# A change to a kernel

A Trainium2 kernel in raw Bass. Each change is traced through the code before it is run; then its result is given, and at the end why.

## The inputs

From the reference program:

~~~python
kernel_name = 'mk_adj_preln_d4_adj_r2_848ea0'
~~~

The reference program's inputs, by name, type and shape:

~~~text
x: float32 [64, 128, 384]
adj: float32 [64, 128, 128]
L0_gnn_Wq: float32 [384, 384]
L0_gnn_bq: float32 [384]
L0_gnn_Wk: float32 [384, 384]
L0_gnn_bk: float32 [384]
L0_gnn_Wv: float32 [384, 384]
L0_gnn_bv: float32 [384]
L0_gnn_beta: float32 []
L1_gnn_W_left: float32 [384, 384]
L1_gnn_b_left: float32 [384]
L1_gnn_W_self: float32 [384, 384]
L1_gnn_b_self: float32 [384]
L1_gnn_W_right: float32 [384, 384]
L1_gnn_b_right: float32 [384]
L1_gnn_gamma: float32 [384]
L1_gnn_beta: float32 [384]
L2_gnn_Wl: float32 [2, 384, 384]
L2_gnn_bl: float32 [2, 384]
L2_gnn_Ws: float32 [2, 384, 384]
L2_gnn_bs: float32 [2, 384]
L2_gnn_Wr: float32 [2, 384, 384]
L2_gnn_br: float32 [2, 384]
L2_gnn_ln_w: float32 [2, 384]
L2_gnn_ln_b: float32 [2, 384]
L3_gnn_Wq: float32 [384, 384]
L3_gnn_Wk: float32 [384, 384]
L3_gnn_Wv: float32 [384, 384]
L3_gnn_bv: float32 [384]
L3_gnn_Wo: float32 [384, 384]
L3_gnn_bo: float32 [384]
~~~

## The kernel

This version passes the check below. Parts that the changes do not touch are left out, as marked.

~~~python
from contextlib import ExitStack
import numpy as np
import concourse.bass as bass
from concourse import mybir
F32 = mybir.dt.float32
F16 = mybir.dt.float16
I32 = mybir.dt.int32
ALU = mybir.AluOpType
ACT = mybir.ActivationFunctionType
AX = mybir.AxisListType
G = 64
P = 128
D = 384
C = D // P
H = 12
HD = D // H
HC = P // HD
VW = HD + 2
EPS_PRE = 1e-5
# ... lines 20 to 25 stand in the diff
    return slice(c * P, (c + 1) * P)
class Turn:
    def __init__(self, eng, phase, t, values=None):
        self.eng, self.phase, self.t, self.values = eng, phase, t, values
# ... lines 30 to 38 left out
    def done(self, k=0, each=1, base=None):
        base = self.phase.base if base is None else base
        return self._value(self._affine(self.t, each, each * (k + 1 + base)))
    def graph(self, k=0):
        return self._value(self.phase.graph_of(self._affine(self.t, 1, k)))
    def graph_done(self, k=0, base=0):
        return self._value(self._affine(self.phase.graph_of(self._affine(self.t, 1, k)), 1, 1 + base))
    def kind(self, k=0):
        return self.phase.kind_of(self._affine(self.t, 1, k))
    def has(self, k):
        return not isinstance(self.t, int) or 0 <= self.t + k < self.phase.tasks
    def slot(self, k=0):
        return (self.t + k) % 2 if isinstance(self.t, int) else (self.t[1] + k) % 2
class Phase:
    tasks = G
    def __init__(self, base=0, first=2, after=0):
        self.base, self.first, self.after = base, first, after
# ... lines 56 to 59 left out
    def run(self, eng, step):
# ... lines 61 to 66 left out
        for t in range(self.tasks - 2, self.tasks + self.after):
            step(Turn(eng, self, t))
class TwoLayerPhase(Phase):
    tasks = 2 * G
    def kind_of(self, t):
        if isinstance(t, int):
            return "first" if t == 0 or (t % 2 and t < self.tasks - 1) else "second"
        return "first" if t[1] % 2 else "second"
# ... lines 75 to 81 stand in the diff
            step(Turn(eng, self, t))
        with eng.Fori(2, G - 1) as i:
# ... lines 84 to 90 stand in the diff
        return
    eng.wait_ge(sem, value)
def three_products(pe, out, stat, move, first=True, last=True):
    pe.matmul(out, stat[0], move[0], start=first, stop=False)
    pe.matmul(out, stat[0], move[1], start=False, stop=False)
    return pe.matmul(out, stat[1], move[0], start=False, stop=last)
def build(nc, ins, out):
    with ExitStack() as ctx:
        def sb(stack, name, shape, dt=F32):
            return stack.enter_context(nc.sbuf_tensor(name, shape, dt))
# ... lines 101 to 108 left out
        raw_bias = sb(ctx, "raw_bias", [P, 10, D])
        ident = sb(ctx, "identity", [P, P])
        beside = sb(ctx, "right_of_left_of_diagonal", [P, 2, P])
        minus_half = sb(ctx, "minus_half", [P, 1])
        ones16 = sb(ctx, "ones16", [P, P], F16)
        adj_tile = sb(ctx, "adj_tile", [P, 2, P])
# ... lines 115 to 118 left out
        scale = sb(ctx, "weight_scale", [P, 4])
        unscale = sb(ctx, "weight_unscale", [P, 4])
# ... lines 121 to 124 left out
        def wait_apart(eng, *awaited):
            eng.wait_ge(tables_ready, 1)
            for semaphore, value in awaited:
                wait(eng, semaphore, value)
        def load_weights(sp, matrices, biases):
            for k, name in enumerate(matrices):
                src = name if not isinstance(name, str) else ins[name]
                sp.dma_start(raw[:, k], src.rearrange("(c p) n -> p c n", p=P)).then_inc(weights_loaded, 16)
            for k, name in enumerate(biases):
                src = name if not isinstance(name, str) else ins[name]
                if len(src.shape) == 0 or src.shape[-1] == 1:
                    sp.dma_start(raw_bias[:, k, 0:1], src.partition_broadcast(P)).then_inc(weights_loaded, 16)
# ... lines 137 to 143 stand in the diff
            n_prepared, n_turned, n_split = prepared["phases"], prepared["turned"], prepared["split"]
            prepared["phases"] += 1
            group_of = {k: g for g, (ms, _) in enumerate(groups) for k in ms}
            work = [(k, c) for k in sorted(group_of) for c in range(C)]
# ... lines 148 to 151 left out
            with nc.Block() as block:
                if load:
                    @block.sync
                    def _(sp):
                        load_weights(sp, *load)
                @block.gpsimd
                def _(pool):
                    if tables:
                        made = sem("tables_made")
                        pool.memset(ident[:, :], 0.0).then_inc(made, 1)
# ... lines 162 to 169 left out
                        pool.affine_select(out=beside[:, 1, :], in_=beside[:, 1, :], compare_op=ALU.is_gt, fill=0.0,
                                           base=0, pattern=[[1, P]], channel_multiplier=-1).then_inc(tables_ready, 1)
# ... lines 172 to 174 left out
                def _(dve):
                    def link(ins_):
                        prepared["chain"] += 1
                        ins_.then_inc(dve_chain, 1)
                        dve.wait_ge(dve_chain, prepared["chain"])
                    link(dve.memset(amax[:, :, :], 0.0))
                    dve.wait_ge(weights_loaded, weights_asked[0] if not load else 16 * (len(load[0]) + len(load[1])))
                    last = None
                    for g, (ms, bs) in enumerate(groups):
                        for n, k in enumerate(ms):
                            last = dve.tensor_reduce(amax[:, g, n:n + 1], raw[:, k], AX.XY, ALU.max,
                                                     apply_absolute_value=True)
                        for n, k in enumerate(bs):
                            last = dve.tensor_reduce(amax[:, g, len(ms) + n:len(ms) + n + 1], raw_bias[:, k], AX.X,
# ... lines 189 to 192 left out
                    link(dve.tensor_scalar(pow2[:, :].bitcast(I32), gall[:, :].bitcast(I32), EXPONENT, None,
                                           ALU.bitwise_and))
                    link(dve.tensor_scalar(pow2[:, :], pow2[:, :], 2.0 ** -60, None, ALU.max))
                    link(dve.reciprocal(scale[:, :], pow2[:, :]))
# ... lines 197 to 206 stand in the diff
                        g = group_of[k]
                        dve.scalar_tensor_tensor(out=w_lo[:, k, c], in0=src, scalar=scale[:, g:g + 1],
                                                 in1=w_hi[:, k, c], op0=ALU.mult, op1=ALU.subtract).then_inc(lo_ready, 1)
                    if extra:
                        extra(dve, link)
                @block.scalar
                def _(act):
                    act.wait_ge(scaled, n_prepared + 1)
                    for n, (k, c) in enumerate(work):
# ... lines 216 to 219 left out
                        act.activation(w_hi[:, k, c], src, ACT.Copy, scale=scale[:, g:g + 1]).then_inc(hi_ready, 1)
                if transposed:
                    @block.tensor
                    def _(pe):
# ... lines 224 to 231 left out
        def attention(tag, w_hi, w_lo, last_layer, next_load, bias_rows=None, v_bias=None, minus_beta=None, out_bias=None):
            with ExitStack() as s:
                h = sb(s, f"{tag}_h", [P, D])
                hT = [sb(s, f"{tag}_hT_{a}", [P, 2, D], F16) for a in ("hi", "lo")]
                qT = [sb(s, f"{tag}_qT_{a}", [P, D], F16) for a in ("hi", "lo")]
                kT = [sb(s, f"{tag}_kT_{a}", [P, D], F16) for a in ("hi", "lo")]
                v = [sb(s, f"{tag}_v_{a}", [P, 2, H, VW], F16) for a in ("hi", "lo")]
# ... lines 239 to 242 left out
                pT = [sb(s, f"{tag}_pT_{a}", [P, H, P], F16) for a in ("hi", "lo")]
# ... lines 244 to 254 left out
                    oT = [sb(s, f"{tag}_oT_{a}", [P, D], F16) for a in ("hi", "lo")]
# ... lines 256 to 295 left out
                with nc.Block() as block:
# ... lines 297 to 307 left out
                            sp.dma_start(adj_tile[:, n_.slot(k), :], ins["adj"][n_.graph(k)]).then_inc(adj_loaded, 16)
# ... lines 309 to 338 left out
                        def add_to_x(n_, k):
                            wait(pool, attended_ready, n_.done(k))
                            wait(pool, x_done, n_.done(k - 1))
                            pool.tensor_tensor(xsum[:, :], attended[:, :], v_bias[:, :], ALU.add).then_inc(xsum_ready, 1)
                            wait_apart(pool, (xsum_ready, n_.done(k)))
                            g = n_.graph(k)
                            pool.tensor_tensor(x[:, g, :], x[:, g, :], xsum[:, :], ALU.add).then_inc(x_done, 1)
# ... lines 346 to 377 left out
                        def turned_hi(n_, k):
                            wait(act, v_psum, n_.done(k - 2))
                            wait(act, hT_psum, n_.done(k))
                            act.activation(hT[0][:, n_.slot(k), :], hT_bank[:, 0:D], ACT.Copy).then_inc(hT_hi, 1)
# ... lines 382 to 441 left out
                        def stats(n_, k):
                            if not last_layer:
                                wait_apart(dve, (x_loaded, n_.done(k, 16)))
                            dve.bn_stats(bn[:, :], x[:, n_.graph(k), :]).then_inc(stats_done, 1)
                        def mean_var(n_, k):
                            wait_apart(dve, (stats_done, n_.done(k)))
                            dve.bn_aggr(mv[:, :], bn[:, :]).then_inc(mean_ready, 1)
                        def var_eps(n_, k):
                            wait(dve, ln_ready, n_.done(k - 1))
                            wait(dve, mean_ready, n_.done(k))
                            dve.tensor_scalar(ve[:, 0:1], mv[:, 1:2], EPS_PRE, None, ALU.add)
                            dve.tensor_scalar(ve[:, 1:2], mv[:, 0:1], -1.0, None, ALU.mult).then_inc(var_ready, 1)
# ... lines 454 to 466 left out
                        def turned_lo(n_, k):
                            wait(dve, hT_hi, n_.done(k))
                            dve.tensor_tensor(hT[1][:, n_.slot(k), :], hT_bank[:, 0:D], hT[0][:, n_.slot(k), :],
                                              ALU.subtract).then_inc(hT_lo, 1)
# ... lines 471 to 592 left out
                    def _(pe):
                        pe.wait_ge(tables_ready, 1)
                        pe.wait_ge(setup, setups)
                        def turn_h(n_, k):
                            wait(pe, hT_lo, n_.done(k - 1))
                            if last_layer:
                                wait(pe, result_ready, n_.done(k - 4, base=0))
                            wait(pe, h_ready, n_.done(k))
                            for c in range(C):
                                mm = pe.transpose(hT_bank[:, c128(c)], h[:, c128(c)], ident[:, :])
                            mm.then_inc(hT_psum, 1)
# ... lines 604 to 613 left out
                        def project_v(n_, k):
                            wait(pe, v_lo, n_.done(k - 1))
                            if last_layer:
                                wait(pe, oT_lo, n_.done(k - 2, base=0))
# ... lines 618 to 621 left out
                        def score(n_):
# ... lines 623 to 629 left out
                            mm.then_inc(s_psum, 1)
# ... lines 631 to 651 left out
                        def project_out(n_, k):
                            wait(pe, oT_lo, n_.done(k, base=0))
# ... lines 654 to 659 left out
                        def step(n_):
# ... lines 661 to 675 left out
                            if n_.has(0):
                                wait(pe, max_ready[C - 1], n_.done())
# ... lines 678 to 687 left out
                                wait(pe, attended_ready, n_.done(-2))
                                attend(n_, -1)
                        phase.run(pe, step)
# ... lines 691 to 711 stand in the diff
                sides = sb(s, f"{tag}_sides", [P, 2, P])
                sidesv = [sb(s, f"{tag}_sides_{a}", [P, 2, P], F16) for a in ("hi", "lo")]
                cx = sb(s, f"{tag}_ctx", [P, D])
                o = sb(s, f"{tag}_o", [P, D])
                og = sb(s, f"{tag}_og", [P, D])
                ob = sb(s, f"{tag}_ob", [P, D])
                bn = sb(s, f"{tag}_bn", [P, 6])
                mv = sb(s, f"{tag}_mean_var", [P, 2])
                ve = sb(s, f"{tag}_var_eps", [P, 2])
# ... lines 721 to 738 stand in the diff
                group = {"only": 0, "first": 0, "second": 1}
                def hTs(n_, k, c):
                    return hT[0][:, n_.slot(k), c128(c)], hT[1][:, n_.slot(k), c128(c)]
                with nc.Block() as block:
                    @block.sync
# ... lines 744 to 752 stand in the diff
                        pool.wait_ge(tables_ready, 1)
                        def norm(n_, k):
                            wait(pool, d["var_ready"], n_.graph_done(k, graph_base))
                            wait(pool, d["h_ready"], n_.graph_done(k, graph_base - 1))
                            pool.tensor_tensor(ln[:, 0:1], ve[:, 0:1], minus_half[:, :], ALU.pow).then_inc(d["rstd_ready"], 1)
                            wait(pool, d["rstd_ready"], n_.graph_done(k, graph_base))
# ... lines 759 to 780 stand in the diff
                                if n_.kind(k - 1) == "first":
# ... lines 782 to 808 stand in the diff
                        act.wait_ge(tables_ready, 1)
                        def normed(n_, k):
                            wait_apart(act, (d["ln_ready"], n_.graph_done(k, graph_base)), (d["hT_psum"], n_.done(k - 1)))
                            act.activation(h[:, :], x[:, n_.graph(k), :], ACT.Relu, bias=ln[:, 1:2],
                                           scale=ln[:, 0:1]).then_inc(d["h_ready"], 1)
                        def turned_hi(n_, k):
# ... lines 815 to 827 stand in the diff
                            act.activation(o[:, :], cx[:, :], ACT.Identity, bias=cln[:, 1:2],
                                           scale=cln[:, 0:1]).then_inc(d["o_ready"], 1)
                        def second_input(n_, k):
                            wait(act, d["tail_ready"], n_.done(k))
                            wait(act, d["hT_psum"], n_.done(k + 1))
                            act.activation(h2[:, :], ob[:, :], ACT.Relu).then_inc(d["h2_ready"], 1)
                        def step(n_):
                            if isinstance(n_.t, int) and n_.t == 0:
# ... lines 836 to 862 stand in the diff
                            dve.tensor_scalar(ve[:, 1:2], mv[:, 0:1], -1.0, None, ALU.mult).then_inc(d["var_ready"], 1)
                        def turned_lo(n_, k):
                            wait(dve, d["hT_hi"], n_.done(k))
                            dve.tensor_tensor(hT[1][:, n_.slot(k), :], hT_bank[:, 0:D], hT[0][:, n_.slot(k), :],
                                              ALU.subtract).then_inc(d["hT_lo"], 1)
                        def row_max(n_):
                            wait(dve, d["u_psum"], n_.done())
                            dve.tensor_reduce(nraw[:, :], u_bank[:, 0:P], AX.X, ALU.max, negate=True).then_inc(d["rmax_ready"], 1)
                            wait(dve, d["rmax_ready"], n_.done())
                            dve.tensor_scalar(nmax[:, :], nraw[:, :], scalev, None, ALU.mult).then_inc(d["nmax_ready"], 1)
                        def mask(n_):
                            wait(dve, d["adj_loaded"], n_.done(0, 16))
# ... lines 875 to 945 stand in the diff
                        def turn_h(n_, k):
                            if n_.kind(k) == "second":
                                wait(pe, d["h2_ready"], n_.graph_done(k))
                                src = h2
                            else:
                                wait(pe, d["h_ready"], n_.graph_done(k, graph_base))
# ... lines 952 to 955 left out
                        def similarity(n_):
                            wait(pe, d["hT_lo"], n_.done())
                            for c in range(C):
                                mm = three_products(pe, u_bank[:, 0:P], hTs(n_, 0, c), hTs(n_, 0, c),
                                                    first=c == 0, last=c == C - 1)
# ... lines 961 to 991 stand in the diff
              ["L1_gnn_b_left", "L1_gnn_b_self", "L1_gnn_b_right", "L1_gnn_gamma", "L1_gnn_beta"])
        L2 = ([ins[f"L2_gnn_W{w}"][n] for n in (0, 1) for w in "lsr"],
              [ins[f"L2_gnn_{b}"][n] for n in (0, 1) for b in ("bl", "bs", "br", "ln_w", "ln_b")])
        L3 = (["L3_gnn_Wq", "L3_gnn_Wk", "L3_gnn_Wv", "L3_gnn_Wo"], ["L3_gnn_bv", "L3_gnn_bo"])
# ... lines 996 to 1037 stand in the diff
            bvT = sb(s, "L3_bvT", [P, C, P])
            bvT16 = [sb(s, f"L3_bvT_{a}", [P, C, P], F16) for a in ("hi", "lo")]
            prepare("W3", w_hi, w_lo, [([0], []), ([1], []), ([2], []), ([3], [])], True)
            turned, split, summed = sem("bv_turned"), sem("bv_split"), sem("bv_summed")
            with nc.Block() as block:
                @block.tensor
                def _(pe):
# ... lines 1045 to 1053 left out
                def _(dve):
# ... lines 1055 to 1058 left out
                    dve.tensor_tensor(bvT16[1][:, :, :], turned_bv, bvT16[0][:, :, :], ALU.subtract).then_inc(split, 1)
# ... lines 1060 to 1082 left out
~~~

## The check

Each version is built for the chip and then run in the instruction-level simulator with its race detector on. The run must end, and the outputs must be finite and agree with the reference within bounds. A version can fail by a data race, a semaphore race, a deadlock, NaN or inf, wrong values, a read of memory that it has not written, or a refusal by the build. The simulator fills memory that was never written with NaN and refuses most reads of bytes that still belong to an earlier tile.

## Change 1, to the kernel above

~~~diff
--- before.py
+++ after.py
@@ -20,6 +20,7 @@
 EPS_LN = 1e-12
 MASKED = -9e15
 LOWEST = -3.4e38
+SMALLEST = 1e-37
 EXPONENT = 0x7F800000
 TOP = 8.0
 def c128(c):
@@ -75,7 +76,6 @@
     def graph_of(self, t):
         if isinstance(t, int):
             return t // 2 + t % 2 if self.kind_of(t) == "first" else (t - 1) // 2 if t % 2 else t // 2 - 1
-        assert t[0] == 2
         return (1, (t[1] + 1) // 2) if t[1] % 2 else (1, t[1] // 2 - 1)
     def run(self, eng, step):
         for t in (0, 1, 2):
@@ -84,7 +84,7 @@
             values = {"i": i}
             step(Turn(eng, self, (2, -1), values))
             step(Turn(eng, self, (2, 0), values))
-        for t in (self.tasks - 3, self.tasks - 2, self.tasks - 1):
+        for t in range(self.tasks - 3, self.tasks + self.after):
             step(Turn(eng, self, t))
 def wait(eng, sem, value):
     if isinstance(value, int) and value <= 0:
@@ -137,7 +137,15 @@
                 else:
                     sp.dma_start(raw_bias[:, k], src.partition_broadcast(P)).then_inc(weights_loaded, 16)
             weights_asked[0] += 16 * (len(matrices) + len(biases))
-        def prepare(tag, w_hi, w_lo, groups, transposed, scaled_biases=(), extra=None, load=None, tables=False):
+        def split_bias_rows(dve, link, rows, high, low, biases):
+            dve.memset(rows[:, :, :], 0.0)
+            for n, (k, g) in enumerate(biases):
+                link(dve.tensor_scalar(high[:, :], raw_bias[:, k], scale[:, g:g + 1], None, ALU.mult))
+                link(dve.scalar_tensor_tensor(out=low[:, :], in0=raw_bias[:, k], scalar=scale[:, g:g + 1],
+                                              in1=high[:, :], op0=ALU.mult, op1=ALU.subtract))
+                dve.tensor_copy(rows[0:1, n, :], high[0:1, :])
+                link(dve.tensor_copy(rows[32:33, n, :], low[32:33, :]))
+        def prepare(tag, w_hi, w_lo, groups, transposed, extra=None, load=None, tables=False):
             reduced, scaled, dve_chain = sem("w_amax"), sem("w_scaled"), sem("w_chain")
             all_max = sem("w_all_max")
             turned, hi_ready, lo_ready = sem("w_turned"), sem("w_hi"), sem("w_lo")
@@ -197,10 +205,6 @@
                     dve.tensor_scalar(scale[:, :], scale[:, :], TOP, None, ALU.mult)
                     dve.tensor_scalar(unscale[:, :], pow2[:, :], 1.0 / TOP, None, ALU.mult).then_inc(scaled, 1)
                     dve.wait_ge(scaled, n_prepared + 1)
-                    for k, g, dst in scaled_biases:
-                        last = dve.tensor_scalar(dst, raw_bias[:, k], scale[:, g:g + 1], None, ALU.mult)
-                    if scaled_biases:
-                        link(last)
                     for n, (k, c) in enumerate(work):
                         dve.wait_ge(hi_ready, n_split + n + 1)
                         src = banks[n % 6][:, 0:D] if transposed else raw[:, k, c]
@@ -691,21 +695,19 @@
         d = {}
         for name in ("adj_loaded", "stats_done", "mean_ready", "var_ready", "rstd_ready", "ln_ready", "h_ready", "h2_ready",
                      "hT_psum", "hT_hi", "hT_lo", "u_psum", "rmax_ready", "nmax_ready", "p_ready", "e_ready", "diag_ready",
-                     "den_ready", "recip_ready", "row_ready", "row2_ready",
-                     "l_psum", "l_sum", "l_hi", "l_lo", "r_psum", "r_sum", "r_hi", "r_lo", "s_psum", "s_sum",
+                     "den_ready", "scaled_den_ready", "eps_ready",
+                     "l_psum", "l_hi", "l_lo", "r_psum", "r_hi", "r_lo", "s_psum", "own_ready",
                      "eT_psum", "a_sum", "a_hi", "a_lo", "c_psum", "ctx_ready", "cstats_done", "cmean_ready", "cvar_ready",
-                     "crstd_ready", "cscale_ready", "cln_ready", "o_ready", "gained", "tail_ready", "x_done"):
+                     "crstd_ready", "cln_ready", "o_ready", "gained", "tail_ready", "x_done"):
             d[name] = None
-        def directed(tag, phase, graph_base, w_hi, w_lo, tables, next_load):
+        def directed(tag, phase, graph_base, w_hi, w_lo, bias_rows, tables, next_load):
             with ExitStack() as s:
                 h = sb(s, f"{tag}_h", [P, D])
                 h2 = sb(s, f"{tag}_h2", [P, D])
                 hT = [sb(s, f"{tag}_hT_{a}", [P, 2, D], F16) for a in ("hi", "lo")]
-                left = sb(s, f"{tag}_left", [P, D])
-                right = sb(s, f"{tag}_right", [P, D])
-                own = sb(s, f"{tag}_own", [P, D])
                 leftv = [sb(s, f"{tag}_left_{a}", [P, D], F16) for a in ("hi", "lo")]
                 rightv = [sb(s, f"{tag}_right_{a}", [P, D], F16) for a in ("hi", "lo")]
+                own = sb(s, f"{tag}_own_weighted", [P, D])
                 e = sb(s, f"{tag}_e", [P, P])
                 em = sb(s, f"{tag}_e_masked", [P, P])
                 junk = sb(s, f"{tag}_junk", [P, P])
@@ -721,18 +723,16 @@
                 ln = sb(s, f"{tag}_ln_scale_bias", [P, 2])
                 cbn = sb(s, f"{tag}_cbn", [P, 6])
                 cmv = sb(s, f"{tag}_cmean_var", [P, 2])
-                cve = sb(s, f"{tag}_cvar_eps", [P, 2, 2])
-                crstd = sb(s, f"{tag}_crstd", [P, 1])
+                cve = sb(s, f"{tag}_cvar_eps", [P, 2])
                 cln = sb(s, f"{tag}_cln_scale_bias", [P, 2])
                 nraw = sb(s, f"{tag}_nraw", [P, 1])
                 nmax = sb(s, f"{tag}_nmax", [P, 1])
                 zsum = sb(s, f"{tag}_zsum", [P, 1])
                 tsum = sb(s, f"{tag}_tsum", [P, 1])
-                diag = sb(s, f"{tag}_diag", [P, 2])
+                diag = sb(s, f"{tag}_diag", [P, 1])
                 den = sb(s, f"{tag}_den", [P, 1])
-                recip = sb(s, f"{tag}_recip", [P, 1])
-                row = sb(s, f"{tag}_row", [P, 2])
-                row2 = sb(s, f"{tag}_row2", [P, 1])
+                scaled_den = sb(s, f"{tag}_scaled_den", [P, 1])
+                eps = sb(s, f"{tag}_eps", [P, 1])
                 scalev = float(D) ** -0.5
                 hT_bank, u_bank, l_bank, r_bank, e_bank, s_bank, c_bank = banks[0:7]
                 W = {"only": 0, "first": 0, "second": 3}
@@ -744,9 +744,10 @@
                     def _(sp):
                         load_weights(sp, *next_load)
                         def step(n_):
-                            before, read = n_.done(-1, 16), n_.done(-2)
-                            wait_apart(sp, (d["adj_loaded"], before), (d["e_ready"], read))
-                            sp.dma_start(adj_tile[:, n_.slot(), :], ins["adj"][n_.graph()]).then_inc(d["adj_loaded"], 16)
+                            if n_.has(0):
+                                before, read = n_.done(-1, 16), n_.done(-2)
+                                wait_apart(sp, (d["adj_loaded"], before), (d["e_ready"], read))
+                                sp.dma_start(adj_tile[:, n_.slot(), :], ins["adj"][n_.graph()]).then_inc(d["adj_loaded"], 16)
                         phase.run(sp, step)
                     @block.gpsimd
                     def _(pool):
@@ -759,22 +760,18 @@
                             pool.tensor_tensor(ln[:, 1:2], ve[:, 1:2], ln[:, 0:1], ALU.mult).then_inc(d["ln_ready"], 1)
                         def ctx_norm(n_, k):
                             wait(pool, d["cvar_ready"], n_.done(k))
-                            wait(pool, d["cscale_ready"], n_.done(k - 1))
-                            pool.tensor_tensor(crstd[:, :], cve[:, n_.slot(k), 0:1], minus_half[:, :], ALU.pow)\
-                                .then_inc(d["crstd_ready"], 1)
+                            wait(pool, d["o_ready"], n_.done(k - 1))
+                            pool.tensor_tensor(cln[:, 0:1], cve[:, 0:1], minus_half[:, :], ALU.pow).then_inc(d["crstd_ready"], 1)
                             wait(pool, d["crstd_ready"], n_.done(k))
-                            wait(pool, d["o_ready"], n_.done(k - 1))
-                            pool.tensor_tensor(cln[:, 0:1], row[:, n_.slot(k):n_.slot(k) + 1], crstd[:, :], ALU.mult)\
-                                .then_inc(d["cscale_ready"], 1)
-                            wait(pool, d["cscale_ready"], n_.done(k))
-                            pool.tensor_tensor(cln[:, 1:2], cve[:, n_.slot(k), 1:2], cln[:, 0:1], ALU.mult).then_inc(d["cln_ready"], 1)
-                        def low(n_, hi_sem, lo_sem, full, pair):
-                            wait(pool, hi_sem, n_.done())
-                            pool.tensor_tensor(pair[1], full, pair[0], ALU.subtract).then_inc(lo_sem, 1)
+                            pool.tensor_tensor(cln[:, 1:2], cve[:, 1:2], cln[:, 0:1], ALU.mult).then_inc(d["cln_ready"], 1)
+                        def sides_lo(n_):
+                            wait(pool, d["a_hi"], n_.done())
+                            pool.tensor_tensor(sidesv[1][:, :, :], sides[:, :, :], sidesv[0][:, :, :],
+                                               ALU.subtract).then_inc(d["a_lo"], 1)
                         def gain(n_, k):
                             wait(pool, d["o_ready"], n_.done(k))
                             wait(pool, d["tail_ready"], n_.done(k - 1))
-                            pool.tensor_tensor(og[:, :], o[:, :], tables[n_.kind(k)][3], ALU.mult).then_inc(d["gained"], 1)
+                            pool.tensor_tensor(og[:, :], o[:, :], tables[n_.kind(k)][0], ALU.mult).then_inc(d["gained"], 1)
                         def offset(n_, k):
                             wait(pool, d["gained"], n_.done(k))
                             if n_.has(k - 1):
@@ -782,27 +779,21 @@
                                     wait(pool, d["h2_ready"], n_.graph_done(k - 1))
                                 else:
                                     wait(pool, d["x_done"], n_.graph_done(k - 1, graph_base))
-                            pool.tensor_tensor(ob[:, :], og[:, :], tables[n_.kind(k)][4], ALU.add).then_inc(d["tail_ready"], 1)
+                            pool.tensor_tensor(ob[:, :], og[:, :], tables[n_.kind(k)][1], ALU.add).then_inc(d["tail_ready"], 1)
                         def step(n_):
                             if isinstance(n_.t, int) and n_.t == 0:
                                 norm(n_, 0)
                                 norm(n_, 1)
                             if n_.has(-1):
                                 ctx_norm(n_, -1)
-                            low(n_, d["l_hi"], d["l_lo"], left[:, :], (leftv[0][:, :], leftv[1][:, :]))
+                            if n_.has(0):
+                                sides_lo(n_)
                             if n_.has(-1):
                                 gain(n_, -1)
-                            low(n_, d["a_hi"], d["a_lo"], sides[:, :, :], (sidesv[0][:, :, :], sidesv[1][:, :, :]))
-                            if n_.has(-1):
                                 offset(n_, -1)
-                            low(n_, d["r_hi"], d["r_lo"], right[:, :], (rightv[0][:, :], rightv[1][:, :]))
                             if n_.has(2) and n_.kind(2) != "second":
                                 norm(n_, 2)
                         phase.run(pool, step)
-                        end = Turn(pool, phase, phase.tasks)
-                        ctx_norm(end, -1)
-                        gain(end, -1)
-                        offset(end, -1)
                     @block.scalar
                     def _(act):
                         act.preload_act_table(ACT.Exp)
@@ -815,13 +806,22 @@
                             wait(act, d["hT_psum"], n_.done(k))
                             act.activation(hT[0][:, n_.slot(k), :], hT_bank[:, 0:D], ACT.Copy).then_inc(d["hT_hi"], 1)
                         def exponent(n_):
-                            wait(act, d["row2_ready"], n_.done(-1))
                             wait(act, d["nmax_ready"], n_.done())
+                            wait(act, d["den_ready"], n_.done(-1))
                             act.activation(e[:, :], u_bank[:, 0:P], ACT.Exp, bias=nmax[:, 0:1], scale=scalev,
                                            accum_out=zsum[:, :]).then_inc(d["p_ready"], 1)
-                        def high(n_, sum_sem, hi_sem, full, pair):
-                            wait(act, sum_sem, n_.done())
-                            act.activation(pair[0], full, ACT.Copy).then_inc(hi_sem, 1)
+                        def values_hi(n_, psum_sem, hi_sem, bank, hi):
+                            wait(act, d["c_psum"], n_.done(-1))
+                            wait(act, psum_sem, n_.done())
+                            act.activation(hi, bank[:, 0:D], ACT.Copy).then_inc(hi_sem, 1)
+                        def sides_hi(n_):
+                            wait(act, d["a_sum"], n_.done())
+                            act.activation(sidesv[0][:, :, :], sides[:, :, :], ACT.Copy).then_inc(d["a_hi"], 1)
+                        def weighted_own(n_):
+                            wait(act, d["s_psum"], n_.done())
+                            wait(act, d["diag_ready"], n_.done())
+                            wait(act, d["ctx_ready"], n_.done(-1))
+                            act.activation(own[:, :], s_bank[:, 0:D], ACT.Copy, scale=diag[:, 0:1]).then_inc(d["own_ready"], 1)
                         def norm_ctx(n_, k):
                             wait(act, d["cln_ready"], n_.done(k))
                             wait(act, d["gained"], n_.done(k - 1))
@@ -836,27 +836,35 @@
                                 normed(n_, 0)
                                 turned_hi(n_, 0)
                                 normed(n_, 1)
-                            exponent(n_)
+                            if n_.has(0):
+                                exponent(n_)
+                                values_hi(n_, d["l_psum"], d["l_hi"], l_bank, leftv[0][:, :])
+                                sides_hi(n_)
                             if n_.has(-1):
                                 norm_ctx(n_, -1)
-                            high(n_, d["l_sum"], d["l_hi"], left[:, :], (leftv[0][:, :],))
-                            high(n_, d["a_sum"], d["a_hi"], sides[:, :, :], (sidesv[0][:, :, :],))
-                            high(n_, d["r_sum"], d["r_hi"], right[:, :], (rightv[0][:, :],))
-                            if n_.has(-1) and n_.kind(-1) == "first":
+                            if n_.has(0):
+                                values_hi(n_, d["r_psum"], d["r_hi"], r_bank, rightv[0][:, :])
+                            soon = n_.has(1) and n_.kind(1) == "second"
+                            if n_.has(-1) and n_.kind(-1) == "first" and soon:
                                 second_input(n_, -1)
                             if n_.has(1):
                                 turned_hi(n_, 1)
+                            if n_.has(0):
+                                weighted_own(n_)
+                            if n_.has(-1) and n_.kind(-1) == "first" and not soon:
+                                second_input(n_, -1)
                             if n_.has(2) and n_.kind(2) != "second":
                                 normed(n_, 2)
                         phase.run(act, step)
-                        norm_ctx(Turn(act, phase, phase.tasks), -1)
                     @block.vector
                     def _(dve):
                         dve.wait_ge(tables_ready, 1)
                         def stats(n_, k):
                             dve.bn_stats(bn[:, :], x[:, n_.graph(k), :]).then_inc(d["stats_done"], 1)
+                        def mean_var(n_, k):
                             wait_apart(dve, (d["stats_done"], n_.graph_done(k, graph_base)))
                             dve.bn_aggr(mv[:, :], bn[:, :]).then_inc(d["mean_ready"], 1)
+                        def var_eps(n_, k):
                             wait(dve, d["ln_ready"], n_.graph_done(k, graph_base - 1))
                             wait(dve, d["mean_ready"], n_.graph_done(k, graph_base))
                             dve.tensor_scalar(ve[:, 0:1], mv[:, 1:2], EPS_PRE, None, ALU.add)
@@ -875,71 +883,94 @@
                             wait(dve, d["p_ready"], n_.done())
                             dve.tensor_tensor_reduce(em[:, :], e[:, :], adj_tile[:, n_.slot(), :], 1.0, 0.0, ALU.mult, ALU.add,
                                                      tsum[:, :]).then_inc(d["e_ready"], 1)
+                        def diagonal(n_):
                             wait(dve, d["e_ready"], n_.done())
                             dve.tensor_tensor_reduce(junk[:, :], em[:, :], ident[:, :], 1.0, 0.0, ALU.mult, ALU.add,
-                                                     diag[:, n_.slot():n_.slot() + 1]).then_inc(d["diag_ready"], 1)
+                                                     diag[:, :]).then_inc(d["diag_ready"], 1)
+                        def denominator(n_):
                             dve.scalar_tensor_tensor(out=den[:, :], in0=zsum[:, :], scalar=1e-10, in1=tsum[:, :],
                                                      op0=ALU.mult, op1=ALU.add).then_inc(d["den_ready"], 1)
-                        def row_scale(n_):
+                        def scaled_denominator(n_):
                             wait(dve, d["den_ready"], n_.done())
-                            dve.reciprocal(recip[:, :], den[:, :]).then_inc(d["recip_ready"], 1)
-                            wait(dve, d["recip_ready"], n_.done())
-                            r = row[:, n_.slot():n_.slot() + 1]
                             g = group[n_.kind()]
-                            dve.tensor_scalar(r, recip[:, :], unscale[:, g:g + 1], None, ALU.mult).then_inc(d["row_ready"], 1)
-                            wait(dve, d["row_ready"], n_.done())
-                            dve.tensor_tensor(row2[:, :], r, r, ALU.mult).then_inc(d["row2_ready"], 1)
-                        def biased(n_, bank, psum_sem, sum_sem, free_sem, full, b):
-                            wait(dve, free_sem, n_.done(-1))
-                            wait(dve, psum_sem, n_.done())
-                            dve.tensor_tensor(full, bank[:, 0:D], b, ALU.add).then_inc(sum_sem, 1)
+                            dve.tensor_scalar(scaled_den[:, :], den[:, :], scale[:, g:g + 1], None,
+                                              ALU.mult).then_inc(d["scaled_den_ready"], 1)
+                        def scaled_eps(n_):
+                            wait(dve, d["scaled_den_ready"], n_.done())
+                            dve.scalar_tensor_tensor(out=eps[:, :], in0=scaled_den[:, :], scalar=EPS_LN, in1=scaled_den[:, :],
+                                                     op0=ALU.mult, op1=ALU.mult).then_inc(d["eps_ready"], 1)
                         def part_sides(n_):
                             wait(dve, d["a_lo"], n_.done(-1))
                             wait(dve, d["eT_psum"], n_.done())
                             dve.tensor_tensor(sides[:, :, :], e_bank[:, 0:P].unsqueeze(1).to_broadcast([P, 2, P]),
                                               beside[:, :, :], ALU.mult).then_inc(d["a_sum"], 1)
-                        def context(n_):
-                            wait(dve, d["s_sum"], n_.done())
-                            wait(dve, d["o_ready"], n_.done(-1))
-                            wait(dve, d["c_psum"], n_.done())
-                            dve.scalar_tensor_tensor(out=cx[:, :], in0=own[:, :], scalar=diag[:, n_.slot():n_.slot() + 1],
-                                                     in1=c_bank[:, 0:D], op0=ALU.mult, op1=ALU.add).then_inc(d["ctx_ready"], 1)
-                            wait_apart(dve, (d["ctx_ready"], n_.done()))
+                        def values_lo(n_, hi_sem, lo_sem, bank, pair):
+                            wait(dve, hi_sem, n_.done())
+                            dve.tensor_tensor(pair[1][:, :], bank[:, 0:D], pair[0][:, :], ALU.subtract).then_inc(lo_sem, 1)
+                        def context(n_, k):
+                            wait(dve, d["own_ready"], n_.done(k))
+                            wait(dve, d["o_ready"], n_.done(k - 1))
+                            wait(dve, d["c_psum"], n_.done(k))
+                            dve.tensor_tensor(cx[:, :], c_bank[:, 0:D], own[:, :], ALU.add).then_inc(d["ctx_ready"], 1)
+                        def context_stats(n_, k):
+                            wait_apart(dve, (d["ctx_ready"], n_.done(k)))
                             dve.bn_stats(cbn[:, :], cx[:, :]).then_inc(d["cstats_done"], 1)
-                            wait_apart(dve, (d["cstats_done"], n_.done()))
+                        def context_mean_var(n_, k):
+                            wait_apart(dve, (d["cstats_done"], n_.done(k)))
                             dve.bn_aggr(cmv[:, :], cbn[:, :]).then_inc(d["cmean_ready"], 1)
-                            wait(dve, d["cmean_ready"], n_.done())
-                            dve.tensor_scalar(cve[:, n_.slot(), 0:1], cmv[:, 1:2], row2[:, 0:1], EPS_LN, ALU.mult, ALU.add)
-                            dve.tensor_scalar(cve[:, n_.slot(), 1:2], cmv[:, 0:1], -1.0, None, ALU.mult)\
-                                .then_inc(d["cvar_ready"], 1)
+                        def context_var_eps(n_, k):
+                            wait(dve, d["cln_ready"], n_.done(k - 1))
+                            wait(dve, d["eps_ready"], n_.done(k))
+                            wait(dve, d["cmean_ready"], n_.done(k))
+                            dve.tensor_scalar(cve[:, 0:1], cmv[:, 1:2], eps[:, 0:1], SMALLEST, ALU.add, ALU.max)
+                            dve.tensor_scalar(cve[:, 1:2], cmv[:, 0:1], -1.0, None, ALU.mult).then_inc(d["cvar_ready"], 1)
                         def add_to_x(n_, k):
                             wait(dve, d["tail_ready"], n_.done(k))
                             g = n_.graph(k)
                             dve.scalar_tensor_tensor(out=x[:, g, :], in0=ob[:, :], scalar=0.0, in1=x[:, g, :],
                                                      op0=ALU.max, op1=ALU.add).then_inc(d["x_done"], 1)
                         def step(n_):
+                            stats_ahead = n_.has(2) and n_.kind(2) != "second"
                             if isinstance(n_.t, int) and n_.t == 0:
-                                stats(n_, 0)
-                                turned_lo(n_, 0)
-                                stats(n_, 1)
-                            b = tables[n_.kind()]
-                            row_max(n_)
-                            if n_.has(2) and n_.kind(2) != "second":
+                                for k in (0, 1):
+                                    stats(n_, k)
+                                    mean_var(n_, k)
+                                    var_eps(n_, k)
+                                    if k == 0:
+                                        turned_lo(n_, 0)
+                            if n_.has(-1):
+                                context(n_, -1)
+                            if n_.has(0):
+                                row_max(n_)
+                            if n_.has(-1):
+                                context_stats(n_, -1)
+                            if n_.has(0):
+                                mask(n_)
+                            if n_.has(-1):
+                                context_mean_var(n_, -1)
+                            if n_.has(0):
+                                diagonal(n_)
+                            if n_.has(-1):
+                                context_var_eps(n_, -1)
+                            if n_.has(0):
+                                denominator(n_)
+                                part_sides(n_)
+                                scaled_denominator(n_)
+                                values_lo(n_, d["l_hi"], d["l_lo"], l_bank, leftv)
+                                scaled_eps(n_)
+                            if n_.has(-2) and n_.kind(-2) != "first":
+                                add_to_x(n_, -2)
+                            if stats_ahead:
                                 stats(n_, 2)
-                            mask(n_)
-                            biased(n_, l_bank, d["l_psum"], d["l_sum"], d["l_lo"], left[:, :], b[0])
-                            row_scale(n_)
-                            part_sides(n_)
-                            biased(n_, r_bank, d["r_psum"], d["r_sum"], d["r_lo"], right[:, :], b[2])
+                            if n_.has(0):
+                                values_lo(n_, d["r_hi"], d["r_lo"], r_bank, rightv)
+                            if stats_ahead:
+                                mean_var(n_, 2)
                             if n_.has(1):
                                 turned_lo(n_, 1)
-                            if n_.has(-1) and n_.kind(-1) != "first":
-                                add_to_x(n_, -1)
-                            wait(dve, d["s_psum"], n_.done())
-                            dve.tensor_tensor(own[:, :], s_bank[:, 0:D], b[1], ALU.add).then_inc(d["s_sum"], 1)
-                            context(n_)
+                            if stats_ahead:
+                                var_eps(n_, 2)
                         phase.run(dve, step)
-                        add_to_x(Turn(dve, phase, phase.tasks), -1)
                     @block.tensor
                     def _(pe):
                         pe.wait_ge(tables_ready, 1)
@@ -961,31 +992,33 @@
                             mm.then_inc(d["u_psum"], 1)
                         def project(n_, part, bank, ready):
                             w = W[n_.kind()] + part
+                            pe.matmul(bank[:, 0:D], ones16[:, :], bias_rows[:, w, :], start=True, stop=False)
                             for c in range(C):
                                 mm = three_products(pe, bank[:, 0:D], hTs(n_, 0, c), (w_hi[:, w, c], w_lo[:, w, c]),
-                                                    first=c == 0, last=c == C - 1)
+                                                    first=False, last=c == C - 1)
                             mm.then_inc(ready, 1)
                         def step(n_):
                             if isinstance(n_.t, int) and n_.t == 0:
                                 turn_h(n_, 0)
-                            similarity(n_)
-                            project(n_, 0, l_bank, d["l_psum"])
-                            wait(pe, d["e_ready"], n_.done())
-                            pe.transpose(e_bank[:, 0:P], em[:, :], ident[:, :]).then_inc(d["eT_psum"], 1)
-                            project(n_, 2, r_bank, d["r_psum"])
-                            if n_.has(1):
-                                turn_h(n_, 1)
-                            wait(pe, d["s_sum"], n_.done(-1))
-                            project(n_, 1, s_bank, d["s_psum"])
-                            wait(pe, d["ctx_ready"], n_.done(-1))
-                            wait(pe, d["a_lo"], n_.done())
-                            wait(pe, d["l_lo"], n_.done())
-                            three_products(pe, c_bank[:, 0:D], (sidesv[0][:, 0, :], sidesv[1][:, 0, :]),
-                                           (leftv[0][:, :], leftv[1][:, :]), first=True, last=False)
-                            wait(pe, d["r_lo"], n_.done())
-                            three_products(pe, c_bank[:, 0:D], (sidesv[0][:, 1, :], sidesv[1][:, 1, :]),
-                                           (rightv[0][:, :], rightv[1][:, :]), first=False, last=True)\
-                                .then_inc(d["c_psum"], 1)
+                            if n_.has(0):
+                                similarity(n_)
+                                project(n_, 0, l_bank, d["l_psum"])
+                                wait(pe, d["e_ready"], n_.done())
+                                pe.transpose(e_bank[:, 0:P], em[:, :], ident[:, :]).then_inc(d["eT_psum"], 1)
+                                project(n_, 2, r_bank, d["r_psum"])
+                                if n_.has(1):
+                                    turn_h(n_, 1)
+                                wait(pe, d["own_ready"], n_.done(-1))
+                                project(n_, 1, s_bank, d["s_psum"])
+                                wait(pe, d["ctx_ready"], n_.done(-1))
+                                wait(pe, d["a_lo"], n_.done())
+                                wait(pe, d["l_lo"], n_.done())
+                                three_products(pe, c_bank[:, 0:D], (sidesv[0][:, 0, :], sidesv[1][:, 0, :]),
+                                               (leftv[0][:, :], leftv[1][:, :]), first=True, last=False)
+                                wait(pe, d["r_lo"], n_.done())
+                                three_products(pe, c_bank[:, 0:D], (sidesv[0][:, 1, :], sidesv[1][:, 1, :]),
+                                               (rightv[0][:, :], rightv[1][:, :]), first=False, last=True)\
+                                    .then_inc(d["c_psum"], 1)
                         phase.run(pe, step)
         L0 = (["L0_gnn_Wq", "L0_gnn_Wk", "L0_gnn_Wv"], ["L0_gnn_bq", "L0_gnn_bk", "L0_gnn_bv", "L0_gnn_beta"])
         L1 = (["L1_gnn_W_left", "L1_gnn_W_self", "L1_gnn_W_right"],
@@ -996,42 +1029,33 @@
         with ExitStack() as s:
             w_hi, w_lo = (sb(s, f"L0_w_{a}", [P, 3, C, D], F16) for a in ("hi", "lo"))
             bias_rows = sb(s, "L0_bias_rows", [P, 2, D], F16)
-            bias_hi = sb(s, "L0_bias_hi", [P, 2, D], F16)
-            bias_lo = sb(s, "L0_bias_lo", [P, 2, D], F16)
+            bias_hi, bias_lo = (sb(s, f"L0_bias_{a}", [P, D], F16) for a in ("hi", "lo"))
             raw_bias_v = sb(s, "L0_bias_v", [P, D])
             minus_beta = sb(s, "L0_minus_beta", [P, 1])
             def bias_operands(dve, link):
-                dve.memset(bias_rows[:, :, :], 0.0)
-                for n in (0, 1):
-                    link(dve.tensor_scalar(bias_hi[:, n, :], raw_bias[:, n], scale[:, n:n + 1], None, ALU.mult))
-                    link(dve.scalar_tensor_tensor(out=bias_lo[:, n, :], in0=raw_bias[:, n], scalar=scale[:, n:n + 1],
-                                                  in1=bias_hi[:, n, :], op0=ALU.mult, op1=ALU.subtract))
-                    dve.tensor_copy(bias_rows[0:1, n, :], bias_hi[0:1, n, :])
-                    dve.tensor_copy(bias_rows[32:33, n, :], bias_lo[32:33, n, :])
+                split_bias_rows(dve, link, bias_rows, bias_hi, bias_lo, ((0, 0), (1, 1)))
                 dve.tensor_copy(raw_bias_v[:, :], raw_bias[:, 2])
                 dve.tensor_scalar(minus_beta[:, :], raw_bias[:, 3, 0:1], -1.0, None, ALU.mult)
             prepare("W0", w_hi, w_lo, [([0], [0]), ([1], [1]), ([2], [])], False, extra=bias_operands, load=L0, tables=True)
             attention("L0", w_hi, w_lo, False, L1, bias_rows=bias_rows, v_bias=raw_bias_v, minus_beta=minus_beta)
         for name in d:
             d[name] = sem(f"dg_{name}")
-        def gain_tables(stack, tag, layers):
-            return {kind: [sb(stack, f"{tag}_{kind}_{b}", [P, D]) for b in ("left", "own", "right", "gain", "offset")]
-                    for kind in layers}
         for tag, phase, base, load, next_load, kinds in (
-                ("L1", Phase(0), 0, L1, L2, ("only",)),
-                ("L2", TwoLayerPhase(G), G, L2, L3, ("first", "second"))):
+                ("L1", Phase(0, after=2), 0, L1, L2, ("only",)),
+                ("L2", TwoLayerPhase(G, after=2), G, L2, L3, ("first", "second"))):
             with ExitStack() as s:
                 w_hi, w_lo = (sb(s, f"{tag}_w_{a}", [P, 3 * len(kinds), C, D], F16) for a in ("hi", "lo"))
-                tabs = gain_tables(s, tag, kinds)
-                def keep_tables(dve, link, tabs=tabs, kinds=kinds):
-                    for n, kind in enumerate(kinds):
-                        for m in (3, 4):
-                            dve.tensor_copy(tabs[kind][m][:, :], raw_bias[:, 5 * n + m])
+                bias_rows = sb(s, f"{tag}_bias_rows", [P, 3 * len(kinds), D], F16)
+                bias_hi, bias_lo = (sb(s, f"{tag}_bias_{a}", [P, D], F16) for a in ("hi", "lo"))
+                gain_offset = sb(s, f"{tag}_gain_offset", [P, len(kinds), 2, D])
+                def keep_biases(dve, link, kinds=kinds, rows=bias_rows, high=bias_hi, low=bias_lo, kept=gain_offset):
+                    split_bias_rows(dve, link, rows, high, low, [(5 * n + m, n) for n in range(len(kinds)) for m in range(3)])
+                    for n in range(len(kinds)):
+                        dve.tensor_copy(kept[:, n], raw_bias[:, 5 * n + 3:5 * n + 5])
                 prepare(f"W{tag}", w_hi, w_lo, [([3 * n, 3 * n + 1, 3 * n + 2], [5 * n, 5 * n + 1, 5 * n + 2])
-                                                for n in range(len(kinds))], True,
-                        scaled_biases=[(5 * n + m, n, tabs[kind][m][:, :]) for n, kind in enumerate(kinds) for m in (0, 1, 2)],
-                        extra=keep_tables)
-                directed(tag, phase, base, w_hi, w_lo, {k: [t[:, :] for t in v] for k, v in tabs.items()}, next_load)
+                                                for n in range(len(kinds))], True, extra=keep_biases)
+                directed(tag, phase, base, w_hi, w_lo, bias_rows,
+                         {kind: [gain_offset[:, n, m] for m in (0, 1)] for n, kind in enumerate(kinds)}, next_load)
         with ExitStack() as s:
             w_hi, w_lo = (sb(s, f"L3_w_{a}", [P, 4, C, D], F16) for a in ("hi", "lo"))
             out_bias = sb(s, "L3_out_bias", [P, D])
~~~

### Trace

1. The hunks, in order.
   - `SMALLEST = 1e-37` is added. The assert in symbolic `graph_of` goes. `TwoLayerPhase.run` ends at `self.tasks + self.after`.
   - `split_bias_rows` is new, and `scaled_biases` leaves `prepare`.
   - Semaphores: the recip, row, `*_sum` and cscale names go; `scaled_den_ready`, `eps_ready` and `own_ready` come.
   - Buffers: `left` and `right` go, `own` becomes a weighted buffer, `cve` and `diag` become single, and `scaled_den` and `eps` are new.
   - SP, Pool, ACT, DVE and PE steps are guarded by `has`. The context work moves one step later and `add_to_x` two steps later.
   - `project` starts with a bias matmul from `ones16` and `bias_rows`.
   - The tables become `gain_offset`, and the phases get `after=2`.

2. Trip counts with G=64. The two-layer run has t=0,1,2, then i=2..62 giving t=2i-1 and 2i, so 3..124, then `range(125, 130)`. The tasks are 0..127 and the tail is 128,129. At t=128 `has(-1)` holds, so context 127 and add 126 run. At t=129 only `has(-2)` holds, so add 127 runs. In the loop `has` is always true, and the extremes t-2=1 and t+2=126 are real tasks. The middle of the plain `Phase.run` is left out, but its last loop already uses `self.after`. The symbolic t keeps factor 2, so the removed assert guarded nothing that now occurs. No task is missed or doubled.

3. Bias rows: are they complete and right before PE reads them? `rows` is zeroed, `high` is linked, `low` is linked, and then partitions 0 and 32 are copied, each to the same partition. Row order is 3n+m, which equals `W[kind] + part` with bases 0 and 3. The bias loads are left, self, right, matching parts 0, 1, 2. The last DVE copies come before the block ends, and L0 ran the same sequence in its own `extra`. `ones16` belongs to the tables; its fill is in lines left out. The kept copy is `[P,2,D]` on both sides. The bias groups are in `amax`, so a scaled bias fits fp16.

4. `project`: the first matmul has `start=True` and the products have `first=False`, one group in one bank. The Trainium skill (PSUM) says `first_mm` clears the whole bank's bits and later writes accumulate, so bias plus products results. Each bank holds only this group, 384 fp32 = 1536 bytes, within 2048.

5. Does the algebra of the norm hold? The old form was var·row² + EPS_LN with row = 1/(den·scale), times row. The new form is var + EPS_LN·(den·scale)², with `scaled_den` = den·`scale`. `unscale` is pow2/TOP and `scale` is TOP/pow2, so they are inverse. An isolated row has den about 1e-10·zsum, with zsum at least about 1; eps then stays above 1e-37 for ordinary scales, and `SMALLEST` keeps pow finite otherwise. `unscale` is no longer needed here, and `scale` is not rewritten until the next `prepare`.

6. Single buffers, step n. `diag`: ACT reads it in `weighted_own(n)`; DVE rewrites it in `diagonal(n+1)`, after `context(n)` waited `own_ready` for n. Ordered. `own`: ACT writes n after `ctx_ready` n-1, which is the reader. `cve`: DVE waits `cln_ready` k-1, which Pool raises after its last read. `cln`: Pool waits `o_ready` k-1. `eps`: written at step n, read at n+1 before `scaled_eps(n+1)` on the same engine, with an `eps_ready` wait for the read. `cx`: rewritten after `o_ready` k-1.

7. `zsum` and `e`: does dropping `row2_ready` open them? `exponent(n)` waits `den_ready` n-1. On DVE `denominator` follows `diagonal`, which waited `e_ready`, so mask's read of `e` and write of `tsum` are finished; `den_ready` itself marks the `zsum` read. `em`: `part_sides(n-1)` waited `eT_psum`, so the transpose has read it before `mask(n)`.

8. PSUM banks now read directly by two engines. `l_bank`: ACT `values_hi` waits `l_psum`; DVE `values_lo` waits `l_hi`, so the two reads never overlap, as the Trainium skill (PSUM) demands for one bank. PE overwrites it in task n+1 after waiting `l_lo` n. `r_bank` is alike with `r_lo`. `s_bank` is read by ACT only, and PE waits `own_ready` n-1. `c_bank` waits `ctx_ready` n-1, and `e_bank` is covered by the `a_lo` wait. `u_bank`: PE waited `e_ready`, after `exponent`. `leftv[0]` is rewritten after `c_psum` n-1, and `leftv[1]` after `l_hi`, hence after that too. `sidesv[0]` follows the same ACT wait; `sidesv[1]` follows `a_hi`.

9. Deadlock at a plain middle step n. DVE begins with `context(n-1)`, needing `own_ready` n-1 and `c_psum` n-1. ACT reaches `weighted_own(n-1)` after `turned_hi(n)`; PE issues `turn_h(n)` and then the own projection, and needs `r_lo` n-1, which DVE gave in its previous step. `norm_ctx(n-1)` needs Pool's `ctx_norm(n-1)`, needing `cvar_ready`, which DVE gives before `part_sides(n)`. ACT gives `sides_hi(n)` before `norm_ctx`, and DVE needs nothing from `norm_ctx` before `values_lo` of r. No cycle.

10. The two-layer edge at t=1. Task 2 is second of graph 0, so PE's `turn_h(2)` needs `h2_ready`=1. ACT at t=1 has `soon` true, and `second_input(0)` comes before `turned_hi(2)`. It needs `tail_ready` for task 0: Pool `ctx_norm(0)`, `sides_lo(1)`, `gain(0)`, `offset(0)`, whose inputs come from DVE before `values_lo` of r, and from ACT before `second_input`. The r projection precedes `turn_h(2)` on PE. Closed.

11. The middle at t=4. Task 3 is first, task 5 first, so not soon: `second_input(3)` follows `weighted_own(4)` and waits `hT_psum` of task 4, which read the old `h2`. Its offset waits `x_done` of task 2, given by DVE at t=4 before `values_lo` of r. At t=126, task 125 is first and 127 second, so soon; offset 125 waits `x_done` of task 124, which DVE adds after `scaled_eps(126)`, needing `l_hi`, earlier on ACT. Closed.

12. Statistics order. `bn`, `mv` and `ve`: `mean_var` waits `stats_done`, `var_eps` waits `mean_ready` and `ln_ready` of the previous graph. Pool gives that from an already issued `var_eps`. At t=0 the pair is done for k=0, then k=1, with `turned_lo(0)` between, fed by `normed(0)`. No loop.

13. Legality and space. Pool touches only SBUF; a Copy activation with a pointer scale is already used for weights; DVE pairs have at most one PSUM tensor. `tensor_scalar` takes one pointer and one immediate. Five tables per kind shrink to two plus fp16 rows, so space falls. Removed semaphores outnumber added ones, and no printed line names a removed one.

14. Weighing: no fault stands. The riskiest new access is ACT's read of `diag` and `s_bank` in `weighted_own`, closed by DVE's `own_ready` wait in `context` and PE's `own_ready` wait. The forecast is a pass, with residual doubt over the lines left out.

Verdict before the run: it passes the check (chance of passing: 83 in 100).

### Result

The version passed the check.

## Why change 1 passed

A near version failed with a data race:

~~~text
RaceCondition: Single-core race (core 0)
WRITE(L0_bias_hi) without proper synchronization with prior op READ(L0_bias_hi) which is DVE instruction #25, but this WRITE is only synchronized with DVE instructions through #24.
Prior Instruction I-118 : DVE TensorCopy wait:S[w_chain]>=7 out=[dt.float16@L0_bias_rows_set:[[768, 1], [1, 384]]] in=[dt.float16@L0_bias_hi_set:[[384, 1], [1, 384]]] 
[cut]
~~~

From that version to this one:

~~~diff
--- before.py
+++ after.py
@@ -145,5 +145,5 @@
                                               in1=high[:, :], op0=ALU.mult, op1=ALU.subtract))
                 dve.tensor_copy(rows[0:1, n, :], high[0:1, :])
-                dve.tensor_copy(rows[32:33, n, :], low[32:33, :])
+                link(dve.tensor_copy(rows[32:33, n, :], low[32:33, :]))
         def prepare(tag, w_hi, w_lo, groups, transposed, extra=None, load=None, tables=False):
             reduced, scaled, dve_chain = sem("w_amax"), sem("w_scaled"), sem("w_chain")
@@ -845,9 +845,12 @@
                             if n_.has(0):
                                 values_hi(n_, d["r_psum"], d["r_hi"], r_bank, rightv[0][:, :])
+                            soon = n_.has(1) and n_.kind(1) == "second"
+                            if n_.has(-1) and n_.kind(-1) == "first" and soon:
+                                second_input(n_, -1)
                             if n_.has(1):
                                 turned_hi(n_, 1)
                             if n_.has(0):
                                 weighted_own(n_)
-                            if n_.has(-1) and n_.kind(-1) == "first":
+                            if n_.has(-1) and n_.kind(-1) == "first" and not soon:
                                 second_input(n_, -1)
                             if n_.has(2) and n_.kind(2) != "second":
~~~

The easiest place to break is the reuse inside `split_bias_rows`. The old L0 code gave each bias its own slot, `bias_hi[:, n, :]`. The new code passes one `[P, D]` pair, `high` and `low`, through every trip. Trip n+1 therefore overwrites `high` while the copy from trip n may still be reading it.

The line that closes this is `link(dve.tensor_copy(rows[32:33, n, :], low[32:33, :]))`. `link` adds an increment to `dve_chain` and makes DVE wait for it before the next trip. The first copy, from `high`, is issued just before it on the same in-order queue, and the run accepts that wait as covering both copies.

The near version lacks that link. Its message names exactly this pair: a WRITE of `L0_bias_hi` against the READ by DVE instruction #25, a TensorCopy into `L0_bias_rows`, with synchronization only through #24. On DVE, queue order alone does not satisfy the detector; that rule comes from the message.

The other differing lines, with `soon`, prevent a second fault, not run. At t=1 `turned_hi(2)` would stand before `second_input(0)`. It needs `hT_psum` for task 2, whose `turn_h` waits for `h2_ready`, which `second_input(0)` gives: a cycle in the L2 phase.

On a chip. No chip run of this version is shown, and a pass in the simulator leaves that open.

The trace in hindsight. Step 10 decided one of the two real risks: `second_input(0)` before `turned_hi(2)`. Step 3 missed the other. Its words "L0 ran the same sequence in its own `extra`" are false: the old L0 used `[P, 2, D]` buffers with a slot per n and no link on the copies, while the new code shares one `[P, D]` pair and links the second copy.

Step 6 closes `eps` with "on the same engine", which the near version's message shows to be insufficient for the detector. The first wait that closes it is `wait(dve, d["den_ready"], n_.done())` in `scaled_denominator`, met only after `denominator`, which is issued after the read of `eps`; the `scaled_den_ready` wait in `scaled_eps` comes later still.

The fill of `ones16` and the middle of `Phase.run` rested on left-out lines; the pass settles both for the simulator.

Step 1 misreads the diff in two small places, neither of which bears on the result. `a_sum` stays in the semaphore list, so not all the `*_sum` names go. `add_to_x` now runs two steps after its task, but it ran one step after it before, so it moves by one step and not by two.

To carry over. When a per-item scratch slot becomes one buffer reused by a loop on one engine, check that a semaphore wait or an explicit drain separates the last read of one trip from the first write of the next. When a producer is moved in an engine's step, check the special trip in which the very next task consumes it.
